# Start-up loads of the first group and of the small constants re-ordered and split by tile, and the maximum over each x1 group taken in one reduction

A Trainium2 kernel in raw Bass, reviewed for correctness before it was run.

## The reference

~~~python
import numpy as np
import jax
import jax.numpy as jnp
def _softmax(x, axis=-1):
    return jax.nn.softmax(x, axis=axis)
def _gelu(x):
    return jax.nn.gelu(x, approximate=True)
def _silu(x):
    return jax.nn.silu(x)
def _sigmoid(x):
    return jax.nn.sigmoid(x)
def _layernorm(x, axis=-1, eps=1e-05):
    m = jnp.mean(x, axis=axis, keepdims=True)
    v = jnp.var(x, axis=axis, keepdims=True)
    return (x - m) / jnp.sqrt(v + eps)
def _scatter_add(tgt, idx, src, axis=0):
    return tgt.at[idx].add(src)
def _segment_sum(src, seg, n):
    return jax.ops.segment_sum(src, seg, n)
kernel_name = 'mk_flamingo_gated_d1_seqx_r2_54b98f'
def setup_inputs(seed: int=0):
    np.random.seed(seed)
    _w = jnp.asarray
    def _rec_inputs():
        import jax
        import jax.numpy as jnp
        _rk = jax.random.key(seed)
        x = -0.0002928 + 1 * jax.random.normal(jax.random.fold_in(_rk, 1), (32, 256, 512), jnp.float32)
        _lenS = 256 - jax.random.randint(jax.random.fold_in(_rk, 7), (32,), 0, max(1, 256 // 4) + 1, jnp.int32)
        _lenS2 = 256 - jax.random.randint(jax.random.fold_in(_rk, 8), (32,), 0, max(1, 256 // 4) + 1, jnp.int32)
        _ctx_1024P = jax.random.normal(jax.random.fold_in(_rk, 11), (32, 16, 512), jnp.float32)
        _ctx_1024c = jax.random.dirichlet(jax.random.fold_in(_rk, 511), 0.3 * jnp.ones((16,), jnp.float32), (32, 256))
        _ctx_1024t = jnp.einsum('bsk,bkd->bsd', _ctx_1024c, _ctx_1024P)
        _ctx_1024t = _ctx_1024t * jax.lax.rsqrt(jnp.mean(jnp.square(_ctx_1024t)) + 1e-12) * 0.953939
        ctx_1024 = -1.39393e-06 + 0.999914 * (_ctx_1024t + 0.3 * jax.random.normal(jax.random.fold_in(_rk, 611), (32, 256, 512), jnp.float32))
        _g = jax.random.normal(jax.random.fold_in(_rk, 9001), (2, 1), jnp.float32)
        _g = jnp.sign(_g) * jnp.maximum(jnp.abs(_g), 1.0) + (_g == 0) * 1.0
        g_xattn = _g[0]
        g_ffn = _g[1]
        return (x, ctx_1024, g_xattn, g_ffn)
    x, ctx_1024, g_xattn, g_ffn = _rec_inputs()
    def _L0_xattn_setup():
        import jax, jax.numpy as jnp
        import numpy as np
        HEADS = 16
        def _mha(query, key, value, Wq, bq, Wk, bk, Wv, bv, Wo, bo):
            B, S, D = query.shape
            dk = D // HEADS
            def proj(x, W, b):
                y = jnp.einsum('bsd,ed->bse', x, W) + b
                return y.reshape(B, S, HEADS, dk).transpose(0, 2, 1, 3)
            q = proj(query, Wq, bq)
            k = proj(key, Wk, bk)
            v = proj(value, Wv, bv)
            scores = jnp.einsum('bhqd,bhkd->bhqk', q, k) / jnp.sqrt(jnp.asarray(dk, q.dtype))
            p = jax.nn.softmax(scores, axis=-1)
            x = jnp.einsum('bhqk,bhkd->bhqd', p, v)
            x = x.transpose(0, 2, 1, 3).reshape(B, S, D)
            return jnp.einsum('bsd,ed->bse', x, Wo) + bo
        key = jax.random.key(seed)
        ks = jax.random.split(key, 8)
        B, S, D = (2, 1024, 512)
        scale = 1.0 / np.sqrt(D)
        return {'query': jax.random.normal(ks[0], (B, S, D), jnp.float32), 'key': jax.random.normal(ks[1], (B, S, D), jnp.float32), 'value': jax.random.normal(ks[2], (B, S, D), jnp.float32), 'Wq': jax.random.normal(ks[3], (D, D), jnp.float32) * scale, 'bq': jnp.zeros((D,), jnp.float32), 'Wk': jax.random.normal(ks[4], (D, D), jnp.float32) * scale, 'bk': jnp.zeros((D,), jnp.float32), 'Wv': jax.random.normal(ks[5], (D, D), jnp.float32) * scale, 'bv': jnp.zeros((D,), jnp.float32), 'Wo': jax.random.normal(ks[6], (D, D), jnp.float32) * scale, 'bo': jnp.zeros((D,), jnp.float32)}
    _L0_xattn_all = _L0_xattn_setup()
    _L0_xattn_in = {k: v for k, v in _L0_xattn_all.items() if k in ('Wq', 'bq', 'Wk', 'bk', 'Wv', 'bv', 'Wo', 'bo')}
    del _L0_xattn_all
    def _L0_ffn_setup():
        import jax, jax.numpy as jnp
        import numpy as np
        QMAX = 127.0
        def _ste_round(v):
            return v + jax.lax.stop_gradient(jnp.round(v) - v)
        def _act_fake_quant(x, clip_factor):
            scale = jax.nn.sigmoid(clip_factor) * jnp.max(jnp.abs(x)) / QMAX
            return jnp.clip(_ste_round(x / scale), -QMAX - 1.0, QMAX) * scale
        def _weight_fake_quant(w):
            scale = jnp.max(jnp.abs(w), axis=1, keepdims=True) / QMAX
            return jnp.clip(_ste_round(w / scale), -QMAX - 1.0, QMAX) * scale
        key = jax.random.key(seed)
        k1, k2, k3, k4 = jax.random.split(key, 4)
        B, S, H, I = (8, 4096, 512, 1408)
        return {'x': jax.random.normal(k1, (B, S, H), dtype=jnp.float32), 'clip_x': jnp.full((1,), 4.0, dtype=jnp.float32), 'clip_down': jnp.full((1,), 4.0, dtype=jnp.float32), 'w_gate': jax.random.normal(k2, (I, H), dtype=jnp.float32) * 0.02, 'w_up': jax.random.normal(k3, (I, H), dtype=jnp.float32) * 0.02, 'w_down': jax.random.normal(k4, (H, I), dtype=jnp.float32) * 0.02}
    _L0_ffn_all = _L0_ffn_setup()
    _L0_ffn_in = {k: v for k, v in _L0_ffn_all.items() if k in ('clip_x', 'clip_down', 'w_gate', 'w_up', 'w_down')}
    del _L0_ffn_all
    return {'x': x, 'ctx_1024': ctx_1024, 'g_xattn': g_xattn, 'g_ffn': g_ffn, 'L0_xattn_Wq': _L0_xattn_in['Wq'], 'L0_xattn_bq': _L0_xattn_in['bq'], 'L0_xattn_Wk': _L0_xattn_in['Wk'], 'L0_xattn_bk': _L0_xattn_in['bk'], 'L0_xattn_Wv': _L0_xattn_in['Wv'], 'L0_xattn_bv': _L0_xattn_in['bv'], 'L0_xattn_Wo': _L0_xattn_in['Wo'], 'L0_xattn_bo': _L0_xattn_in['bo'], 'L0_ffn_clip_x': _L0_ffn_in['clip_x'], 'L0_ffn_clip_down': _L0_ffn_in['clip_down'], 'L0_ffn_w_gate': _L0_ffn_in['w_gate'], 'L0_ffn_w_up': _L0_ffn_in['w_up'], 'L0_ffn_w_down': _L0_ffn_in['w_down']}
def reference(x, ctx_1024, g_xattn, g_ffn, L0_xattn_Wq, L0_xattn_bq, L0_xattn_Wk, L0_xattn_bk, L0_xattn_Wv, L0_xattn_bv, L0_xattn_Wo, L0_xattn_bo, L0_ffn_clip_x, L0_ffn_clip_down, L0_ffn_w_gate, L0_ffn_w_up, L0_ffn_w_down):
    import jax
    import jax.numpy as jnp
    def _L0_xattn_ref(query, key, value, Wq, bq, Wk, bk, Wv, bv, Wo, bo):
        import jax, jax.numpy as jnp
        import numpy as np
        HEADS = 16
        def _mha(query, key, value, Wq, bq, Wk, bk, Wv, bv, Wo, bo):
            B, S, D = query.shape
            dk = D // HEADS
            def proj(x, W, b):
                y = jnp.einsum('bsd,ed->bse', x, W) + b
                return y.reshape(B, S, HEADS, dk).transpose(0, 2, 1, 3)
            q = proj(query, Wq, bq)
            k = proj(key, Wk, bk)
            v = proj(value, Wv, bv)
            scores = jnp.einsum('bhqd,bhkd->bhqk', q, k) / jnp.sqrt(jnp.asarray(dk, q.dtype))
            p = jax.nn.softmax(scores, axis=-1)
            x = jnp.einsum('bhqk,bhkd->bhqd', p, v)
            x = x.transpose(0, 2, 1, 3).reshape(B, S, D)
            return jnp.einsum('bsd,ed->bse', x, Wo) + bo
        return _mha(query, key, value, Wq, bq, Wk, bk, Wv, bv, Wo, bo)
    def _L0_ffn_ref(x, clip_x, clip_down, w_gate, w_up, w_down):
        import jax, jax.numpy as jnp
        import numpy as np
        QMAX = 127.0
        def _ste_round(v):
            return v + jax.lax.stop_gradient(jnp.round(v) - v)
        def _act_fake_quant(x, clip_factor):
            scale = jax.nn.sigmoid(clip_factor) * jnp.max(jnp.abs(x)) / QMAX
            return jnp.clip(_ste_round(x / scale), -QMAX - 1.0, QMAX) * scale
        def _weight_fake_quant(w):
            scale = jnp.max(jnp.abs(w), axis=1, keepdims=True) / QMAX
            return jnp.clip(_ste_round(w / scale), -QMAX - 1.0, QMAX) * scale
        xq = _act_fake_quant(x, clip_x[0])
        gate = jnp.einsum('bsh,ih->bsi', xq, _weight_fake_quant(w_gate))
        up = jnp.einsum('bsh,ih->bsi', xq, _weight_fake_quant(w_up))
        h = _act_fake_quant(jax.nn.silu(gate) * up, clip_down[0])
        return jnp.einsum('bsi,hi->bsh', h, _weight_fake_quant(w_down))
    x = x + jnp.tanh(g_xattn[0]) * _L0_xattn_ref(_layernorm(x, axis=-1), ctx_1024, ctx_1024, L0_xattn_Wq, L0_xattn_bq, L0_xattn_Wk, L0_xattn_bk, L0_xattn_Wv, L0_xattn_bv, L0_xattn_Wo, L0_xattn_bo)
    x = x + jnp.tanh(g_ffn[0]) * _L0_ffn_ref(_layernorm(x, axis=-1), L0_ffn_clip_x, L0_ffn_clip_down, L0_ffn_w_gate, L0_ffn_w_up, L0_ffn_w_down)
    return x
_drawn_inputs = setup_inputs
def setup_inputs(seed=0):
    import zlib
    import numpy as np
    out = dict(_drawn_inputs(seed))
    spreads = {'L0_xattn_bq': (0.0, 0.44),
     'L0_xattn_bk': (0.0, 0.8),
     'L0_xattn_bv': (0.0, 0.1),
     'L0_xattn_bo': (0.0, 0.1)}
    factors = {}
    for name, (base, spread) in spreads.items():
        noise = np.random.default_rng([zlib.crc32(name.encode()), seed]).standard_normal(out[name].shape)
        drawn = base * np.exp(spread * noise) if base else spread * noise
        out[name] = jnp.asarray(drawn.astype(out[name].dtype))
    for name, factor in factors.items():
        out[name] = (out[name] * factor).astype(out[name].dtype)
    return out
~~~

## The kernel before

This version passed the check below.

Parts that the change does not touch are left out, as marked.

~~~python
from contextlib import ExitStack
import concourse.bass as bass
from concourse import mybir
F32 = mybir.dt.float32
F16 = mybir.dt.float16
I32 = mybir.dt.int32
BF16 = mybir.dt.bfloat16
ALU = mybir.AluOpType
ACT = mybir.ActivationFunctionType
AX_X = mybir.AxisListType.X
RMAX = bass.bass_isa.ReduceOp.max
P = 128
WS = 16.0
QMAX = 127.0
MAGIC = 1.5 * 2.0 ** 23
EPS = 1e-5
NEWTON = 3
RSQRT_BITS = 1597463007.0
HIST = ("hi", "lo")
def gated_block_kernel(nc, x, ctx, g_xattn, g_ffn, Wq, bq, Wk, bk, Wv, bv, Wo, bo,
                       clip_x, clip_down, w_gate, w_up, w_down, out):
    B, S, D = x.shape
    I = w_gate.shape[0]
    H = 16
    DK = D // H
    G = 2 * S
    NG = B * S // G
    NT = G // P
    KC = D // P
    HPC = P // DK
    IC = I // P
    KH = S // P
    NU = H * 2 // 2
    NGR = NU // 2
    assert G == 512 and KC == 4 and NT == 4 and I % P == 0 and KH == 2
    SC = WS * WS
    STK = 6 * 16
    xg = x.rearrange("b s d -> (b s) d").rearrange("(g t p) d -> g p t d", t=NT, p=P)
    cg = ctx.rearrange("b s d -> (b s) d").rearrange("(g t p) d -> g p t d", t=NT, p=P)
    og = out.rearrange("b s d -> (b s) d").rearrange("(g t p) d -> g p t d", t=NT, p=P)
    h_dram = nc.dram_tensor("h_spill", [NG, P, IC * G], F32, kind="Internal").ap()
    qk_dram = nc.dram_tensor("qk_spill", [KC, P, 4, G], F16, kind="Internal").ap()
    wgu_dram = nc.dram_tensor("wgu_turned", [P, 2 * (w_gate.shape[0] // P), x.shape[2]], BF16, kind="Internal").ap()
    wd_dram = nc.dram_tensor("wd_turned", [P, w_gate.shape[0] // P, x.shape[2]], BF16, kind="Internal").ap()
    es = ExitStack()
    with es:
        sem_names = {}
        def sem(name):
            return es.enter_context(nc.semaphore(name))
        def alloc(stack, name, shape, dt):
            return stack.enter_context(nc.sbuf_tensor(name, shape, dt))
# ... lines 52 to 56 left out
        rstd2 = alloc(es, "rstd2", [P, NG * NT], F32)
        amax2 = alloc(es, "amax2", [P, NG * NT], F32)
        wsc = alloc(es, "wsc", [P, 2 * IC + KC], F32)
        winv = alloc(es, "winv", [P, 2 * IC + KC], F32)
        small = alloc(es, "small", [P, 64], F32)
        def col(k):
            return small[:, k:k + 1]
        (GX, GF, CX, CD, TGX, TGX256, TGF, M1, M1A, SIGX, SIGD, SX, INVX, M2, M2A, SH, INVH,
         CDN, EX, ED, EX1, ED1, S1, S2, TGX16, SPARE, SPARE2) = range(27)
        p1 = ExitStack()
        xbuf = alloc(p1, "xbuf", [P, NT, D], F32)
        cbuf = alloc(p1, "cbuf", [P, NT, D], F32)
        xh = alloc(p1, "xh", [P, NT, D], F16)
# ... lines 70 to 83 left out
        xres = alloc(p1, "xres", [P, NT, D], F32)
        ndev = alloc(p1, "ndev", [P, NT, D], F32)
        tgbo = alloc(p1, "tgbo", [P, D], F32)
        bvr = alloc(p1, "bvr", [P, 2, KC, P], F16)
        bqk = alloc(p1, "bqk", [P, 3, KC], F32)
        bst = alloc(p1, "bst", [P, NT, 6], F32)
        mv = alloc(p1, "mv", [P, NT, 2], F32)
# ... lines 91 to 125 left out
        pbs = [es.enter_context(nc.psum_tensor(f"bank{n}", [P, 512], F32)) for n in range(4, 8)]
        spair = [es.enter_context(nc.psum_tensor(f"spair{n}", [P, 2, 512], F32)) for n in range(2)]
# ... lines 128 to 131 left out
        ident_ready = sem("ident_ready")
        small_in = sem("small_in")
        bias_in = sem("bias_in")
        tanh_done = sem("tanh_done")
        const_done = sem("const_done")
# ... lines 137 to 143 left out
        w_copied_s = sem("w_copied_s")
        x_in = sem("x_in")
        c_in = sem("c_in")
        x_stats = sem("x_stats")
# ... lines 148 to 175 left out
        norm_done = sem("norm_done")
        o_hi = sem("o_hi")
        o_lo = sem("o_lo")
        v_mm = sem("v_mm")
        v_ready = sem("v_ready")
        o_mm = sem("o_mm")
        res_in = sem("res_in")
        res_bias = sem("res_bias")
        x1_ready = sem("x1_ready")
        x1_stored = sem("x1_stored")
        x1_stats = sem("x1_stats")
        x1_mv = sem("x1_mv")
        x1_rstd = sem("x1_rstd")
        x1_dev = sem("x1_dev")
        x1_max = sem("x1_max")
        x1_ends = sem("x1_ends")
        x1_far = sem("x1_far")
        exp_part = sem("exp_part")
        x1_top_half = sem("x1_top_half")
        warm = sem("warm")
        m1_spread = sem("m1_spread")
        x0_mm = sem("x0_mm")
        bv_hi = sem("bv_hi")
        bv_lo = sem("bv_lo")
        bo_mm = sem("bo_mm")
        bo_ready = sem("bo_ready")
        fw_in = sem("fw_in")
        fw_max = sem("fw_max")
        fw_scale = sem("fw_scale")
        fw_inv = sem("fw_inv")
        fw_round = sem("fw_round")
        fw_top = sem("fw_top")
        fw_int = sem("fw_int")
        fw_turned = sem("fw_turned")
        fw_out = sem("fw_out")
        gate_up_in = sem("gate_up_in")
        down_in = sem("down_in")
# ... lines 213 to 258 left out
        pr_parts = pr_flat[:, NT * D:2 * NT * D].bitcast(F16)
        w_buf = (xres[:, :, :], ndev[:, :, :], v[:, :, :], pr_flat[:, 0:NT * D].rearrange("p (t d) -> p t d", t=NT))
        w_hb = (oh[:, :, :], pr_parts[:, 0:NT * D].rearrange("p (t d) -> p t d", t=NT))
        w_lb = (ol[:, :, :], pr_parts[:, NT * D:2 * NT * D].rearrange("p (t d) -> p t d", t=NT))
# ... lines 263 to 266 left out
        NPAIR = IC
        NPIECE = NPAIR + KC
        def piece_cols(k):
            return (2 * k, 2 * k + 2) if k < NPAIR else (2 * IC + k - NPAIR, 2 * IC + k - NPAIR + 1)
        def piece_loads(k):
            return 32 * min(k + 1, NPAIR) + 16 * max(k + 1 - NPAIR, 0)
        def piece_turns(k):
            return 32 * min(k + 1, NPAIR) + 48 * max(k + 1 - NPAIR, 0)
        def piece_rounds(k):
            return 2 * min(k + 1, NPAIR) + max(k + 1 - NPAIR, 0)
        def piece_tile(buf, a):
            return buf[:, a * D:a * D + D]
# ... lines 279 to 282 left out
        KEPT = 6
        NS = NG - KEPT
        ORDER = [NG - 6, NG - 5, NG - 2, NG - 1, NG - 4, NG - 3]
        hq = [w[:, :, :].rearrange("p t d -> p (t d)") for w in (wgT, wuT)]
        KEPT_H = [hk[:, :], yh[:, :], hb[:, 0, :], hb[:, 1, :], hres[:, 0, :], hres[:, 1, :]]
        def h_place(n, par):
            return KEPT_H[ORDER.index(n)] if isinstance(n, int) and n >= NS else hb[:, par, :]
        RING = [KEPT_H[0]] + KEPT_H[2:]
        def h_read(m):
            return KEPT_H[m] if m < KEPT else RING[(m - KEPT) % len(RING)]
        PIECES = [(0, 2), (2, 6), (6, IC)]
# ... lines 294 to 307 left out
        def chunk_side(i, g):
            return (g % KC, g // KC) if i == 0 else (g // 2, g % 2)
        def halves_of(i, c):
            return KC + c + 1 if i == 0 else i * 8 + 2 * c + 2
        LAST = NG - 1
        def chunk_batch(j, g):
            return (g % KC, g // KC) if j == LAST else (g // 2, g % 2)
        def x1_bank(j, t):
            return pj[t % 2] if j == LAST else pj[t % 3]
        def score_place(j, u):
            return 2 if j == LAST and u < 12 and u % 3 == 2 else u % 3 if j == LAST and u < 12 else u % 2
        def score_bank(j, u, a):
            k = score_place(j, u)
            return pj[a][:, :] if k == 2 else spair[k][:, a, :]
        def pv_bank(j, g):
            return pj[2] if j == LAST and g % 2 == 1 else obank
        @block.sync
        def _(sp):
            sp.dma_start(xbuf[:, :, :], xg[0]).then_inc(x_in, 16)
            sp.dma_start(small[:, GX:GX + 1], g_xattn.partition_broadcast(P)).then_inc(small_in, 16)
            sp.dma_start(small[:, GF:GF + 1], g_ffn.partition_broadcast(P)).then_inc(small_in, 16)
            sp.dma_start(small[:, CX:CX + 1], clip_x.partition_broadcast(P)).then_inc(small_in, 16)
            sp.dma_start(small[:, CD:CD + 1], clip_down.partition_broadcast(P)).then_inc(small_in, 16)
            sp.dma_start(w_buf[0], w_nat[0]).then_inc(w_in[0], 16)
            sp.dma_start(w_buf[1], w_nat[1]).then_inc(w_in[1], 16)
            sp.dma_start(cbuf[:, :, :], cg[0]).then_inc(c_in, 16)
            for m in range(2, 4):
                sp.dma_start(w_buf[m], w_nat[m]).then_inc(w_in[m], 16)
            def load_x(n):
                wait(sp, x_hi, n * NT, alone=True)
                wait(sp, x_lo, n * NT, alone=True)
                sp.dma_start(xbuf[:, :, :], xg[n]).then_inc(x_in, 16)
            def load_c(n):
                wait(sp, c_hi, n * NT, alone=True)
                wait(sp, c_lo, n * NT, alone=True)
                sp.dma_start(cbuf[:, :, :], cg[n]).then_inc(c_in, 16)
            def turn_x(n):
                wait(sp, qk_mm, n * 8 if n != 1 else KC)
                for t in range(NT):
                    for s, (part, done) in enumerate(((xh, x_hi), (xl, x_lo))):
                        wait(sp, done, n * NT + t + 1, alone=True)
                        sp.dma_start_transpose(xT[:, :, s, t * P:t * P + P], part[:, t, :]).then_inc(xT_in, 16)
            def turn_c(n, par):
                wait(sp, qk_mm, n * 8 - 8, alone=True)
                wait(sp, v_mm, n * NT - NT, alone=True)
                for t in range(NT):
                    for s, (part, done) in enumerate(((ch, c_hi), (cl, c_lo))):
# ... lines 355 to 374 left out
            def load_res(j):
                wait(sp, x1_stored, j * 16, alone=True)
                wait(sp, x1_dev, j * NT, alone=True)
                sp.dma_start(xres[:, :, :], xg[j]).then_inc(res_in, 16)
            def store_x1(j):
                wait(sp, x1_ready, j * NT + NT, alone=True)
# ... lines 381 to 479 left out
            def turn_f(n, par):
                wait(sp, gu_mm, (n - 1) * 2 * IC)
                for half in range(2):
                    wait(sp, f_int, 2 * n + half)
                    for t in (2 * half, 2 * half + 1):
                        sp.dma_start_transpose(xqT[:, par, :, t * P:t * P + P], xq[:, t, :]).then_inc(f_dma, 16)
            for n in range(NS):
# ... lines 487 to 528 left out
        def _(pool):
# ... lines 530 to 542 left out
            def low_x(n, t):
                wait(pool, x_hi, n * NT + t + 1)
                wait(pool, xT_in, n * 128)
                pool.tensor_tensor(xl[:, t, :], xbuf[:, t, :], xh[:, t, :], ALU.subtract).then_inc(x_lo, 1)
            def root(n, which):
                dst, done = ((rstd, x_rstd), (r2, x1_rstd))[which]
# ... lines 549 to 573 left out
            def residual(j, t):
                wait(pool, res_in, j * 16 + 16)
                pool.tensor_tensor(xres[:, t, :], xres[:, t, :], tgbo[:, :], ALU.add).then_inc(res_bias, 1)
            def x1_rstds(j):
                root(j, 1)
# ... lines 579 to 625 left out
        def _(act):
            def constants():
                act.wait_ge(small_in, 64)
                act.activation(small[:, TGX:TGX + 1], small[:, GX:GX + 1], ACT.Tanh).then_inc(tanh_done, 1)
                act.activation(small[:, TGF:TGF + 1], small[:, GF:GF + 1], ACT.Tanh).then_inc(tanh_done, 1)
                act.activation(small[:, EX:EX + 1], small[:, CX:CX + 1], ACT.Exp, scale=-1.0).then_inc(sig_exp, 1)
                act.activation(small[:, ED:ED + 1], small[:, CD:CD + 1], ACT.Exp, scale=-1.0).then_inc(sig_exp, 1)
            def high_c(n, t):
                if t == 0:
# ... lines 635 to 637 left out
            def high_x(n, t):
                wait(act, x_norm, n * NT + t + 1)
                if t == 0:
                    wait(act, xT_in, n * 128)
                act.activation(xh[:, t, :], xbuf[:, t, :], ACT.Copy).then_inc(x_hi, 1)
            def qk_high(i, g):
                c, w = chunk_side(i, g)
                wait(act, qk_mm, i * 8 + g + 1)
                wait(act, spilled[c], i * 16)
                act.activation(parts[:, c, 2 * w, :], pj[(g + 1) % 3][:, :], ACT.Identity,
                               bias=bqk[:, w, c:c + 1]).then_inc(qk_hi, 1)
            def v_copy(i, t):
                wait(act, v_mm, i * NT + t + 1)
# ... lines 651 to 654 left out
                k = score_place(j, u)
                if k == 2:
                    for a in range(2):
                        act.activation(pr[:, u % 4, a, :, :].rearrange("p b q -> p (b q)"), pj[a][:, :], ACT.Exp,
                                       scale=1.0 / (SC * float(DK) ** 0.5)).then_inc((exp_part, exp_done)[a], 1)
                    return
                act.activation(pr[:, u % 4, :, :, :].rearrange("p a b q -> p (a b q)"),
                               spair[k][:, :, :].rearrange("p a q -> p (a q)"), ACT.Exp,
                               scale=1.0 / (SC * float(DK) ** 0.5)).then_inc(exp_done, 1)
            def o_high(j, g):
                c, b = chunk_batch(j, g)
                wait(act, norm_done, j * NGR + g + 1)
                wait(act, v_mm, j * NT + NT)
                act.activation(oh[:, c, b * S:b * S + S], o32[:, g % 4, :], ACT.Copy).then_inc(o_hi, 1)
            def mT_copy(i):
                wait(act, mT_mm, i + 1)
                wait(act, mrow_in, i * 16)
                act.activation(mT[:, :], obank[0:H * 2 * KH, 0:P], ACT.Copy, scale=-1.0 / SC).then_inc(mT_ready, 1)
            act.dma_start(bqk[:, 0, :], bq.rearrange("(c p) -> p c", p=P), allow_slow_non_contiguous=True).then_inc(bias_in, 16)
            act.dma_start(bqk[:, 1, :], bk.rearrange("(c p) -> p c", p=P), allow_slow_non_contiguous=True).then_inc(bias_in, 16)
            act.dma_start(bqk[:, 2, :], bv.rearrange("(c p) -> p c", p=P), allow_slow_non_contiguous=True).then_inc(bias_in, 16)
            act.dma_start(tgbo[:, :], bo.partition_broadcast(P)).then_inc(bias_in, 16)
            def w_high(m):
                act.wait_ge(w_in[m], 16)
                wait(act, w_turned, 4 * m - 4)
                act.activation(w_hb[m % 2], w_buf[m], ACT.Copy, scale=WS).then_inc(w_hi, 1)
            def w_copy(u):
                wait(act, w_turned, u + 1)
                act.activation(wT[u // KC][:, u % KC, :, :].rearrange("p a e -> p (a e)"), w_bank(u).bitcast(F16),
                               ACT.Copy).then_inc(w_copied_s, 1)
            def x0_copy(t):
                wait(act, x0_mm, t + 1)
                act.activation(x0_place(t), x0_turned(t), ACT.Copy).then_inc(xT_in, 32)
            for t in range(NT):
                high_x(0, t)
            w_high(0)
            x0_copy(1)
            w_high(1)
            x0_copy(3)
            for t in range(NT):
# ... lines 695 to 719 left out
            def piece_round(k, a):
# ... lines 721 to 723 left out
                part = piece_tile(wf, a) if k < NPAIR else wf[:, :]
                at = piece_cols(k)[0] + (a if k < NPAIR else 0)
                act.activation(part, part, ACT.Identity, scale=winv[:, at:at + 1],
                               bias=small[:, S1:S1 + 1]).then_inc(fw_round, 1)
            def body(i, j, nxt):
# ... lines 729 to 767 left out
            def x_spread(n, r, par, t):
                if t == 0:
                    wait(act, f_in[par], r * 16 + 16)
                at = bass.ds(n * NT + t, 1)
                act.activation(x2[:, par, t, :], x2[:, par, t, :], ACT.Identity, scale=rstd2[:, at],
                               bias=shift2[:, at]).then_inc(f_norm, 1)
            def x_scale(n, par, t):
                wait(act, f_norm, n * NT + t + 1)
# ... lines 776 to 815 left out
        def _(dve):
# ... lines 817 to 819 left out
            def constants():
                dve.wait_ge(tanh_done, 2)
                dve.wait_ge(bias_in, 64)
                dve.tensor_scalar(small[:, TGX256:TGX256 + 1], small[:, TGX:TGX + 1], 1.0 / SC, None,
                                  ALU.mult).then_inc(const_done, 1)
                dve.tensor_scalar(tgbo[:, :], tgbo[:, :], small[:, TGX:TGX + 1], None, ALU.mult).then_inc(const_done, 1)
                dve.tensor_scalar(bqk[:, 0:2, :], bqk[:, 0:2, :], WS, None, ALU.mult).then_inc(const_done, 1)
                dve.tensor_scalar(small[:, TGX16:TGX16 + 1], small[:, TGX:TGX + 1], 1.0 / WS, None, ALU.mult).then_inc(const_done, 1)
                dve.wait_ge(sig_exp, 2)
# ... lines 829 to 832 left out
                    dve.reciprocal(small[:, b:b + 1], small[:, a:a + 1]).then_inc(const_done, 1)
            def weight_parts(m):
                dve.wait_ge(w_hi, m + 1)
                wait(dve, w_turned, 4 * m - 4)
                dve.scalar_tensor_tensor(out=w_lb[m % 2], in0=w_buf[m], scalar=WS,
                                         in1=w_hb[m % 2], op0=ALU.mult, op1=ALU.subtract).then_inc(w_lo, 1)
            def w_copy(u):
                wait(dve, w_turned, u + 1)
                dve.tensor_copy(wT[u // KC][:, u % KC, :, :].rearrange("p a e -> p (a e)"),
                                w_bank(u).bitcast(F16)).then_inc(w_copied_v, 1)
            def guess(n, which):
                src, moments = ((mv, x_mv), (mv2, x1_mv))[which]
                wait(dve, moments, n * NT + NT)
                dve.tensor_scalar(ve[:, which, :], src[:, :, 1], EPS, None, ALU.add).then_inc(var_eps[which], 1)
                wait(dve, var_eps[which], n + 1)
                dve.tensor_scalar(rt[:, which, :].bitcast(I32), ve[:, which, :].bitcast(I32), -0.5, RSQRT_BITS,
                                  ALU.mult, ALU.add).then_inc(guessed[which], 1)
            def x_tile_stats(n, t):
                wait(dve, x_in, n * 16 + 16)
                dve.bn_stats(bst[:, t, :], xbuf[:, t, :]).then_inc(x_stats, 1)
            def x_moments(n):
                for t in range(NT):
                    wait(dve, x_stats, n * NT + t + 1, alone=True)
                    dve.bn_aggr(mv[:, t, :], bst[:, t, :]).then_inc(x_mv, 1)
                guess(n, 0)
            def x_prep_stats(n):
                for t in range(NT):
                    x_tile_stats(n, t)
                x_moments(n)
            def x_norm_tile(n, t):
                if t == 0:
                    wait(dve, x_rstd, n + 1)
                    wait(dve, x_mv, n * NT + NT)
                dve.tensor_scalar(xbuf[:, t, :], xbuf[:, t, :], mv[:, t, 0:1], rstd[:, t:t + 1],
                                  ALU.subtract, ALU.mult).then_inc(x_norm, 1)
            def x_prep_norm(n):
                for t in range(NT):
                    x_norm_tile(n, t)
            def qk_low(i, g):
                c, w = chunk_side(i, g)
                wait(dve, qk_hi, i * 8 + g + 1)
                dve.scalar_tensor_tensor(out=parts[:, c, 2 * w + 1, :], in0=pj[(g + 1) % 3][:, :], scalar=bqk[:, w, c:c + 1],
                                         in1=parts[:, c, 2 * w, :], op0=ALU.add, op1=ALU.subtract).then_inc(qk_lo, 1)
            def norm(j, g):
# ... lines 877 to 889 left out
            def key_max(i, u):
                c, b, half = u // 4, (u // 2) % 2, u % 2
                h = HPC * c + 2 * half
                wait(dve, max_mm, i * NU + u + 1)
                dve.tensor_reduce(mx[:, h:h + 2, b, :], spair[u % 2][:, :, :].rearrange("p a (q k) -> p a q k", q=KH),
                                  AX_X, ALU.max).then_inc(max_done, 1)
            def value_bias():
                for c in range(KC):
                    dve.tensor_scalar(bvr[:, 0, c, :], ones32[:, :], bqk[:, 2, c:c + 1], None, ALU.mult).then_inc(bv_hi, 1)
                for c in range(KC):
                    wait(dve, bv_hi, c + 1)
                    dve.scalar_tensor_tensor(out=bvr[:, 1, c, :], in0=ones32[:, :], scalar=bqk[:, 2, c:c + 1],
                                             in1=bvr[:, 0, c, :], op0=ALU.mult, op1=ALU.subtract).then_inc(bv_lo, 1)
            def output_bias():
                wait(dve, bo_mm, 1)
                dve.scalar_tensor_tensor(out=tgbo[:, :], in0=obank[:, :], scalar=small[:, TGX16:TGX16 + 1], in1=tgbo[:, :],
                                         op0=ALU.mult, op1=ALU.add).then_inc(bo_ready, 1)
            def x1_tile(j, t):
# ... lines 908 to 912 left out
            def x1_tile_stats(j, t):
                wait(dve, x1_ready, j * NT + t + 1)
                dve.bn_stats(bst2[:, t, :], xres[:, t, :]).then_inc(x1_stats, 1)
            def x1_measure(j):
                for t in range(NT):
                    wait(dve, x1_stats, j * NT + t + 1, alone=True)
                    dve.bn_aggr(mv2[:, t, :], bst2[:, t, :]).then_inc(x1_mv, 1)
                guess(j, 1)
            def x1_shifts(j):
                wait(dve, x1_rstd, j + 1)
                wait(dve, x1_mv, j * NT + NT)
                at = bass.ds(j * NT, NT)
                dve.scalar_tensor_tensor(out=shift2[:, at], in0=mv2[:, :, 0], scalar=-1.0, in1=r2[:, :],
                                         op0=ALU.mult, op1=ALU.mult)
                dve.tensor_copy(rstd2[:, at], r2[:, :])
            def x1_spread(j, t):
                dve.tensor_scalar(ndev[:, t, :], xres[:, t, :], mv2[:, t, 0:1], r2[:, t:t + 1],
                                  ALU.subtract, ALU.mult).then_inc(x1_dev, 1)
            def x1_top(j, half):
                at = bass.ds(j * NT + 2 * half, 2)
                wait(dve, x1_dev, j * NT + 2 * half + 2)
                op = dve.tensor_reduce(amax2[:, at], ndev[:, 2 * half:2 * half + 2, :], AX_X, ALU.max,
                                       apply_absolute_value=True)
                op.then_inc(x1_top_half if half == 0 else x1_max, 1)
            def x1_tile_ends(t):
                wait(dve, x1_ready, LAST * NT + t + 1)
                dve.tensor_reduce(xends[:, 0, t:t + 1], xres[:, t, :], AX_X, ALU.max).then_inc(x1_ends, 1)
                dve.tensor_reduce(xends[:, 1, t:t + 1], xres[:, t, :], AX_X, ALU.min).then_inc(x1_ends, 1)
            def x1_far_ends():
                wait(dve, x1_ends, 2 * NT)
                wait(dve, x1_mv, LAST * NT + NT)
                dve.tensor_tensor(xends[:, 0, :], xends[:, 0, :], mv2[:, :, 0], ALU.subtract).then_inc(x1_far, 1)
                dve.tensor_tensor(xends[:, 1, :], mv2[:, :, 0], xends[:, 1, :], ALU.subtract).then_inc(x1_far, 1)
                wait(dve, x1_far, 2)
                dve.tensor_tensor(xends[:, 0, :], xends[:, 0, :], xends[:, 1, :], ALU.max).then_inc(x1_far, 1)
            def x1_top_last():
                wait(dve, x1_far, 3)
                wait(dve, x1_rstd, LAST + 1)
                dve.tensor_tensor(amax2[:, LAST * NT:NG * NT], xends[:, 0, :], r2[:, :], ALU.mult).then_inc(x1_max, 1)
            def piece_max(k):
                a, b = piece_cols(k)
                wait(dve, fw_in, piece_loads(k))
                src = wf[:, 0:2 * D].rearrange("p (t d) -> p t d", d=D) if k < NPAIR else wf[:, :]
                dve.tensor_reduce(wsc[:, a:b], src, AX_X, ALU.max, apply_absolute_value=True).then_inc(fw_max, 1)
            def piece_scale(k):
                a, b = piece_cols(k)
# ... lines 959 to 962 left out
            def piece_int(k):
# ... lines 964 to 967 left out
                wait(dve, fw_top, k + 1)
                dve.tensor_scalar(wi[:, 0:n], wi[:, 0:n], -QMAX - 1.0, None, ALU.max).then_inc(fw_int, 1)
            x_prep_stats(0)
            def x0_copy(t):
# ... lines 972 to 1005 left out
            def body(i, j, before, nxt):
                if i is not None:
                    qk_low(i, 0)
                    qk_low(i, 1)
                if before is not None:
                    x1_shifts(before)
                for g in range(NGR - 1):
                    norm(j, g)
                    if i is not None and g + 2 < 8:
                        qk_low(i, g + 2)
                    if nxt is not None:
                        if g < 2:
                            x_tile_stats(nxt, 2 * g)
                            x_tile_stats(nxt, 2 * g + 1)
                        if g == 1:
                            x_moments(nxt)
                        if g >= 3:
                            x_norm_tile(nxt, g - 3)
                    if before is not None:
                        if g < 2:
                            x1_spread(before, 2 * g)
                            x1_spread(before, 2 * g + 1)
                        if g in (1, 3):
                            x1_top(before, g // 2)
                    if i is not None:
                        if g == 3:
                            piece_max(j)
                            piece_scale(j)
                        if g == (6 if j < NPAIR else 5):
                            piece_int(j)
                    else:
                        if g == 3:
                            wait(dve, fw_scale, NPIECE)
                            for c in range(KC):
                                dve.tensor_scalar(diag[:, c, :], id32[:, :], wsc[:, 2 * IC + c:2 * IC + c + 1], None,
                                                  ALU.mult).then_inc(diag_ready, 1)
                if i is not None:
                    key_max(i, 0)
                    key_max(i, 1)
                norm(j, NGR - 1)
                if i is not None:
                    for u in range(2, 10):
# ... lines 1048 to 1061 left out
                        x1_tile_stats(j, t)
                    x1_measure(j)
                else:
                    for t in range(NT):
                        x1_tile(j, t)
                        x1_tile_stats(j, t)
                        if t < 2:
                            x1_tile_ends(t)
                    x1_measure(j)
                    for t in range(2, NT):
                        x1_tile_ends(t)
                    x1_far_ends()
            body(1, 0, None, 2)
            for i in range(2, NG):
                body(i, i - 1, i - 2, i + 1 if i + 1 < NG else None)
            body(None, NG - 1, NG - 2, None)
            x1_top_last()
            dve.wait_ge(x1_max, NG)
            dve.wait_ge(x1_top_half, NG - 1)
            dve.tensor_reduce(small[:, M1:M1 + 1], amax2[:, :], AX_X, ALU.max).then_inc(m1_part, 1)
            dve.wait_ge(m1_part, 1)
            dve.wait_ge(diag_mm, 1)
            dve.tensor_scalar(diag[:, 0, :], id32[:, :], small[:, M1:M1 + 1], None, ALU.mult).then_inc(m1_part, 1)
            x1_shifts(NG - 1)
            dve.wait_ge(m1_spread, 1)
            dve.tensor_reduce(small[:, M1A:M1A + 1], pj[2][:, 0:P], AX_X, ALU.max).then_inc(m1_all, 1)
            dve.wait_ge(const_done, 8)
            dve.wait_ge(m1_all, 1)
            dve.tensor_scalar(small[:, SX:SX + 1], small[:, M1A:M1A + 1], small[:, SIGX:SIGX + 1], 1.0 / QMAX,
                              ALU.mult, ALU.mult).then_inc(sc_step, 1)
            dve.wait_ge(sc_step, 1)
            dve.reciprocal(small[:, INVX:INVX + 1], small[:, SX:SX + 1]).then_inc(sc_step, 1)
            dve.tensor_scalar(gsc[:, :, :], wsc[:, 0:2 * IC].rearrange("p (m t) -> p m t", m=2), small[:, SX:SX + 1], None,
                              ALU.mult).then_inc(sc_step, 1)
            dve.wait_ge(sc_step, 3)
            def first_ints():
                for t in range(NT):
                    wait(dve, f_round, t + 1)
                    if t < NT - 1:
                        dve.tensor_scalar(xq[:, t, :], x2[:, 0, t, :], MAGIC, QMAX, ALU.subtract,
                                          ALU.min).then_inc(f_tile_top, 1)
                        wait(dve, f_tile_top, t + 1)
                        dve.tensor_scalar(xq[:, t, :], xq[:, t, :], -QMAX - 1.0, None, ALU.max).then_inc(f_tile_int, 1)
                    else:
                        dve.tensor_scalar(xq[:, t, :], x2[:, 0, t, :], MAGIC, QMAX, ALU.subtract,
                                          ALU.min).then_inc(f_top, 2)
                        wait(dve, f_top, 2)
                        dve.tensor_scalar(xq[:, t, :], xq[:, t, :], -QMAX - 1.0, None, ALU.max).then_inc(f_int, 1)
                wait(dve, f_turned, 2)
                dve.tensor_copy(xqT[:, 0, 2:4, :].rearrange("p a e -> p (a e)"), pj[1][:, :].bitcast(BF16)).then_inc(f_ready, 1)
            def f_limit(n, par, half, first=False):
                if half == 0:
                    if first:
                        wait(dve, f_turned, 2)
                    else:
                        wait(dve, f_dma, (n - 1) * 64)
                wait(dve, f_round, n * NT + 2 * half + 2)
                part = slice(2 * half, 2 * half + 2)
                dve.tensor_scalar(xq[:, part, :], x2[:, par, part, :], MAGIC, QMAX, ALU.subtract,
                                  ALU.min).then_inc(f_top, 1)
            def f_floor(n, half):
                wait(dve, f_top, n * 2 + half + 1)
                part = slice(2 * half, 2 * half + 2)
                dve.tensor_scalar(xq[:, part, :], xq[:, part, :], -QMAX - 1.0, None, ALU.max).then_inc(f_int, 1)
            def h_tile(n, par, t):
                k = par * IC + t
# ... lines 1128 to 1132 left out
            def h_measure(n, par, t):
                wait(dve, h_done, n * IC + t + 1)
                dve.tensor_reduce(amaxh[:, bass.ds(n * IC + t, 1)], h_place(n, par)[:, t * G:t * G + G], AX_X,
                                  ALU.max, apply_absolute_value=True).then_inc(h_max, 1)
            def group(n, par, r, nxt, first=False):
                wait(dve, h_out[par], r * 16)
# ... lines 1139 to 1158 left out
            dve.wait_ge(h_max, NG * IC)
            dve.tensor_reduce(small[:, M2:M2 + 1], amaxh[:, :], AX_X, ALU.max).then_inc(m2_part, 1)
            dve.wait_ge(m2_all, 1)
            dve.tensor_scalar(small[:, SH:SH + 1], small[:, M2A:M2A + 1], small[:, SIGD:SIGD + 1], 1.0 / QMAX,
# ... lines 1163 to 1168 left out
            def h_quant(n, par):
# ... lines 1170 to 1172 left out
                wait(dve, ht_done, n + 1)
                dve.tensor_scalar(hq[par], hq[par], -QMAX - 1.0, None, ALU.max).then_inc(hq_ready, 1)
            def y_tile(m, t):
                wait(dve, d_mm, m * NT + t + 1)
# ... lines 1177 to 1179 left out
            for k, (a, b) in enumerate(PIECES):
# ... lines 1181 to 1186 left out
                dve.tensor_scalar(part, part, -QMAX - 1.0, None,
                                  ALU.max).then_inc(hq_ready if last else hq_first, 1)
            for m in range(NG):
                if m + 1 < NG:
# ... lines 1191 to 1194 left out
        def _(pe):
# ... lines 1196 to 1224 left out
            def three(dst, pairs, first=0, end=KC):
# ... lines 1226 to 1231 left out
                return last
            def qk(i, g, par, before=None, part=None):
                c, w = chunk_side(i, g)
                src = (xT, cT[:, par, :, :, :])[w]
# ... lines 1236 to 1242 left out
                if g >= 3:
                    wait(pe, qk_lo, i * 8 + g - 2)
                elif before is not None:
                    wait(pe, x1_ready, before * NT + 2 + g)
                elif i > 0:
                    wait(pe, v_ready, i * NT)
# ... lines 1249 to 1304 left out
            def score(j, u):
                (c, b), half = chunk_batch(j, u // 2), u % 2
                if u == 0:
                    wait(pe, mrow_in, j * 16 + 16)
                if b == 0 and half == 0:
                    wait(pe, stacked[c], (j + 1) * STK)
                if j == LAST and u == 2:
# ... lines 1312 to 1319 left out
                for a in range(2):
                    h = HPC * c + 2 * half + a
                    for kh in range(KH):
                        last = pe.matmul(score_bank(j, u, a)[:, kh * S:kh * S + S],
# ... lines 1324 to 1326 left out
            def pv(j, g):
# ... lines 1328 to 1341 left out
                for ones in (False, True):
                    for kh in range(KH):
                        for a in range(HPC):
                            h = HPC * c + a
                            at = S if ones else 0
                            last = pe.matmul(bank[DK * a:DK * a + DK, at:at + S],
                                             onesP[:, :] if ones else v[:, 2 * b + kh, DK * h:DK * h + DK],
# ... lines 1349 to 1377 left out
            pe.wait_ge(stack_ready, 2)
            def body(i, j, par, before):
                if j == 0:
                    turn_max(0)
# ... lines 1382 to 1490 left out
_INS = ['x', 'ctx_1024', 'g_xattn', 'g_ffn', 'L0_xattn_Wq', 'L0_xattn_bq', 'L0_xattn_Wk', 'L0_xattn_bk',
        'L0_xattn_Wv', 'L0_xattn_bv', 'L0_xattn_Wo', 'L0_xattn_bo', 'L0_ffn_clip_x', 'L0_ffn_clip_down',
        'L0_ffn_w_gate', 'L0_ffn_w_up', 'L0_ffn_w_down']
def kernel(**inputs):
# ... lines 1495 to 1500 left out
    for name in _INS:
        a = _np.ascontiguousarray(inputs[name])
        arrays[f"in_{name}_dram"] = a
        args.append(nc.dram_tensor(f"in_{name}_dram", a.shape, _mybir.dt.from_np(a.dtype), kind="ExternalInput").ap())
    shape = _np.shape(inputs['x'])
    out = nc.dram_tensor("out_0_dram", shape, _mybir.dt.float32, kind="ExternalOutput").ap()
# ... lines 1507 to 1510 left out
~~~

## The change

The kernel should begin its first layernorm statistics sooner: the first x group is loaded as four tile-sized DMAs at the head of the SP queue, and each `bn_stats` waits only for its own tile. The small gate, clip and bias loads move behind the weight and context loads on the same queue, which frees the scalar engine's queue at the start. Separately, the two half reductions of `ndev` become one reduction over all four tiles, run later in the body, so VectorE issues fewer instructions and one semaphore goes away.

~~~diff
--- before.py
+++ after.py
@@ -190,9 +190,8 @@
         x1_max = sem("x1_max")
         x1_ends = sem("x1_ends")
         x1_far = sem("x1_far")
         exp_part = sem("exp_part")
-        x1_top_half = sem("x1_top_half")
         warm = sem("warm")
         m1_spread = sem("m1_spread")
         x0_mm = sem("x0_mm")
         bv_hi = sem("bv_hi")
@@ -322,18 +321,23 @@
         def pv_bank(j, g):
             return pj[2] if j == LAST and g % 2 == 1 else obank
         @block.sync
         def _(sp):
-            sp.dma_start(xbuf[:, :, :], xg[0]).then_inc(x_in, 16)
-            sp.dma_start(small[:, GX:GX + 1], g_xattn.partition_broadcast(P)).then_inc(small_in, 16)
-            sp.dma_start(small[:, GF:GF + 1], g_ffn.partition_broadcast(P)).then_inc(small_in, 16)
-            sp.dma_start(small[:, CX:CX + 1], clip_x.partition_broadcast(P)).then_inc(small_in, 16)
-            sp.dma_start(small[:, CD:CD + 1], clip_down.partition_broadcast(P)).then_inc(small_in, 16)
+            for t in range(NT):
+                sp.dma_start(xbuf[:, t, :], xg[0][:, t, :]).then_inc(x_in, 16)
             sp.dma_start(w_buf[0], w_nat[0]).then_inc(w_in[0], 16)
             sp.dma_start(w_buf[1], w_nat[1]).then_inc(w_in[1], 16)
             sp.dma_start(cbuf[:, :, :], cg[0]).then_inc(c_in, 16)
             for m in range(2, 4):
                 sp.dma_start(w_buf[m], w_nat[m]).then_inc(w_in[m], 16)
+            sp.dma_start(small[:, GX:GX + 1], g_xattn.partition_broadcast(P)).then_inc(small_in, 16)
+            sp.dma_start(small[:, GF:GF + 1], g_ffn.partition_broadcast(P)).then_inc(small_in, 16)
+            sp.dma_start(small[:, CX:CX + 1], clip_x.partition_broadcast(P)).then_inc(small_in, 16)
+            sp.dma_start(small[:, CD:CD + 1], clip_down.partition_broadcast(P)).then_inc(small_in, 16)
+            sp.dma_start(bqk[:, 0, :], bq.rearrange("(c p) -> p c", p=P), allow_slow_non_contiguous=True).then_inc(bias_in, 16)
+            sp.dma_start(bqk[:, 1, :], bk.rearrange("(c p) -> p c", p=P), allow_slow_non_contiguous=True).then_inc(bias_in, 16)
+            sp.dma_start(bqk[:, 2, :], bv.rearrange("(c p) -> p c", p=P), allow_slow_non_contiguous=True).then_inc(bias_in, 16)
+            sp.dma_start(tgbo[:, :], bo.partition_broadcast(P)).then_inc(bias_in, 16)
             def load_x(n):
                 wait(sp, x_hi, n * NT, alone=True)
                 wait(sp, x_lo, n * NT, alone=True)
                 sp.dma_start(xbuf[:, :, :], xg[n]).then_inc(x_in, 16)
@@ -669,12 +673,8 @@
             def mT_copy(i):
                 wait(act, mT_mm, i + 1)
                 wait(act, mrow_in, i * 16)
                 act.activation(mT[:, :], obank[0:H * 2 * KH, 0:P], ACT.Copy, scale=-1.0 / SC).then_inc(mT_ready, 1)
-            act.dma_start(bqk[:, 0, :], bq.rearrange("(c p) -> p c", p=P), allow_slow_non_contiguous=True).then_inc(bias_in, 16)
-            act.dma_start(bqk[:, 1, :], bk.rearrange("(c p) -> p c", p=P), allow_slow_non_contiguous=True).then_inc(bias_in, 16)
-            act.dma_start(bqk[:, 2, :], bv.rearrange("(c p) -> p c", p=P), allow_slow_non_contiguous=True).then_inc(bias_in, 16)
-            act.dma_start(tgbo[:, :], bo.partition_broadcast(P)).then_inc(bias_in, 16)
             def w_high(m):
                 act.wait_ge(w_in[m], 16)
                 wait(act, w_turned, 4 * m - 4)
                 act.activation(w_hb[m % 2], w_buf[m], ACT.Copy, scale=WS).then_inc(w_hi, 1)
@@ -847,9 +847,9 @@
                 wait(dve, var_eps[which], n + 1)
                 dve.tensor_scalar(rt[:, which, :].bitcast(I32), ve[:, which, :].bitcast(I32), -0.5, RSQRT_BITS,
                                   ALU.mult, ALU.add).then_inc(guessed[which], 1)
             def x_tile_stats(n, t):
-                wait(dve, x_in, n * 16 + 16)
+                wait(dve, x_in, n * 16 + 64 if n > 0 else t * 16 + 16)
                 dve.bn_stats(bst[:, t, :], xbuf[:, t, :]).then_inc(x_stats, 1)
             def x_moments(n):
                 for t in range(NT):
                     wait(dve, x_stats, n * NT + t + 1, alone=True)
@@ -927,14 +927,13 @@
                 dve.tensor_copy(rstd2[:, at], r2[:, :])
             def x1_spread(j, t):
                 dve.tensor_scalar(ndev[:, t, :], xres[:, t, :], mv2[:, t, 0:1], r2[:, t:t + 1],
                                   ALU.subtract, ALU.mult).then_inc(x1_dev, 1)
-            def x1_top(j, half):
-                at = bass.ds(j * NT + 2 * half, 2)
-                wait(dve, x1_dev, j * NT + 2 * half + 2)
-                op = dve.tensor_reduce(amax2[:, at], ndev[:, 2 * half:2 * half + 2, :], AX_X, ALU.max,
-                                       apply_absolute_value=True)
-                op.then_inc(x1_top_half if half == 0 else x1_max, 1)
+            def x1_top(j):
+                at = bass.ds(j * NT, NT)
+                wait(dve, x1_dev, j * NT + NT)
+                dve.tensor_reduce(amax2[:, at], ndev[:, :, :], AX_X, ALU.max,
+                                  apply_absolute_value=True).then_inc(x1_max, 1)
             def x1_tile_ends(t):
                 wait(dve, x1_ready, LAST * NT + t + 1)
                 dve.tensor_reduce(xends[:, 0, t:t + 1], xres[:, t, :], AX_X, ALU.max).then_inc(x1_ends, 1)
                 dve.tensor_reduce(xends[:, 1, t:t + 1], xres[:, t, :], AX_X, ALU.min).then_inc(x1_ends, 1)
@@ -1024,10 +1023,10 @@
                     if before is not None:
                         if g < 2:
                             x1_spread(before, 2 * g)
                             x1_spread(before, 2 * g + 1)
-                        if g in (1, 3):
-                            x1_top(before, g // 2)
+                        if g == 4:
+                            x1_top(before)
                     if i is not None:
                         if g == 3:
                             piece_max(j)
                             piece_scale(j)
@@ -1076,9 +1075,8 @@
                 body(i, i - 1, i - 2, i + 1 if i + 1 < NG else None)
             body(None, NG - 1, NG - 2, None)
             x1_top_last()
             dve.wait_ge(x1_max, NG)
-            dve.wait_ge(x1_top_half, NG - 1)
             dve.tensor_reduce(small[:, M1:M1 + 1], amax2[:, :], AX_X, ALU.max).then_inc(m1_part, 1)
             dve.wait_ge(m1_part, 1)
             dve.wait_ge(diag_mm, 1)
             dve.tensor_scalar(diag[:, 0, :], id32[:, :], small[:, M1:M1 + 1], None, ALU.mult).then_inc(m1_part, 1)
~~~

## The check

The check is the build for the chip, then a run in the instruction-level simulator with its race detector on. The run must end, and the outputs must be finite and agree with the reference within bounds. The ways it can end:

A. it passes
B. a data race: two accesses to the same memory (SBUF, PSUM or DRAM) that nothing orders, a PSUM bank conflict among them
C. a semaphore race: a wait that different increments can meet, or an increment or clear that is not ordered with a wait and can change what the wait sees
D. deadlock or hang: instructions wait on each other for ever, whether the build finds the cycle, the simulator stops, or the run times out
E. NaN or inf turns up in an output or on the way
F. wrong values: finite, but they differ from the reference by more than the check allows
G. a read of memory that was never written or still holds another tile's data, or an access out of bounds
H. the build refuses the kernel: no space, an operand or instruction that the hardware rules do not allow, or a check of the builder such as low-precision accumulation
I. the chip stops the program with an error

## The review, before the run

**`x_in` on the first group (least trusted).** SP now issues, with no wait between them, `sp.dma_start(xbuf[:, t, :], xg[0][:, t, :]).then_inc(x_in, 16)` for t = 0..3. All four are in flight together and all four raise one semaphore.

VectorE waits with `wait(dve, x_in, n * 16 + 64 if n > 0 else t * 16 + 16)`, so at 16, 32, 48 and 64. Only the wait at 64 names a unique set of increments. The value 16 can come from tile 0 alone, from tile 1 alone, or from a mix of partial completions.

The Trainium skill, "DMA: Bandwidth & Descriptors", states that a DMA's increments come from up to 16 engines that finish independently. It adds that completion is not FIFO for one issuing engine, and that two DMAs in flight on one semaphore can pass a wait before the first has landed. Sharing the SP queue is therefore no order.

Nothing else orders `dve.bn_stats(bst[:, t, :], xbuf[:, t, :])` for t = 0, 1, 2 after the DMA of its tile. If increments mix, `bn_stats` reads a tile still being written.

The old code had one DMA and one wait at 16, which was exact. The rest of the kernel keeps that discipline:
- The weight loads use `w_in[m]`, one semaphore for each load in flight.
- `f_in[par]` and `h_out[par]` are split by parity, and `spilled[c]` by chunk.
- `small_in` and `bias_in` are shared by four DMAs, but are waited on only at the total of 64.

The new waits at 16, 32 and 48 are the only partial waits on a shared DMA semaphore in the code shown. The doubt is whether the detector treats equal-shaped DMAs of one queue as ordered. If it does, the version passes.

**`x_in` on later groups.** After group 0 the count is 64, and each `load_x(n)` adds 16. Group 1 waits for 80 and group 15 for 304, both exact. `load_x(n)` waits for `x_hi` and `x_lo` at `n * NT`. These follow normalisation, which needs all four `x_mv`, so no first-group load is then in flight. Safe.

**Moved constant loads.** `small_in` still gets 4 × 16 = 64 against `act.wait_ge(small_in, 64)`. `bias_in` still gets 64 against `dve.wait_ge(bias_in, 64)`. The SP instructions ahead of them in the block have no waits, so later issue cannot close a cycle. Destinations, dtypes and `allow_slow_non_contiguous` are unchanged, and both queues are HWDGE. Safe.

**`x1_top` merged.** NU = 16 and NGR = 8, so `for g in range(NGR - 1)` covers 0..6 and `g == 4` is reached once per body. The four `x1_spread` calls run at g = 0 and 1. The reduction waits `x1_dev` at `j * NT + NT`, the same value as the old second half. The next write of `ndev` is the next body's `x1_spread`, on the same engine and later, behind VectorE's own waits in `norm` (such as `sums_turned`) that come after the reduction, as before. `load_res` protects `xres` through `x1_dev`, which still counts four per group.

**`x1_max` count.** `before` runs from 0 to 14, giving 15 increments. `x1_top_last` adds one, so `dve.wait_ge(x1_max, NG)` at 16 is met exactly. The dropped `x1_top_half` wait covered halves that the single reduction now covers. All 64 columns of `amax2` are written.

**Shapes and numerics.** `xg[0][:, t, :]` is [128, 512], matching `xbuf[:, t, :]`. The reduction takes [128, 4, 512] to [128, 4]. A maximum does not depend on its grouping, so no value changes.

**PSUM and space.** No bank or allocation changes; one semaphore fewer.

Chances: A 0.25, B 0.08, C 0.59, D 0.02, E 0.01, F 0.02, G 0.01, H 0.01, I 0.01.

Forecast: C

## The result

The version failed with a semaphore race.

~~~text
SemaphoreRace: DVE (I-6618) waits for semaphore $118 x_in >= 16, which can be met by SP (I-52) (incremented it to 16) and also by SP (I-55) (incremented it to 64): on hardware the wait may pass after either.
~~~

## The repair

A later version passed the same check. Against the failing version:

~~~diff
--- before.py
+++ after.py
@@ -136,18 +136,19 @@
         const_done = sem("const_done")
         stack_ready = sem("stack_ready")
         w_in = [sem(f"w_in{n}") for n in range(4)]
         ones_ready = sem("ones_ready")
         w_hi = sem("w_hi")
         w_lo = sem("w_lo")
         w_turned = sem("w_turned")
         w_copied_v = sem("w_copied_v")
         w_copied_s = sem("w_copied_s")
+        x0_in = [sem(f"x0_in{t}") for t in range(NT)]
         x_in = sem("x_in")
         c_in = sem("c_in")
         x_stats = sem("x_stats")
         x_mv = sem("x_mv")
         x_rstd = sem("x_rstd")
         var_eps = [sem("x_var_eps"), sem("x1_var_eps")]
         guessed = [sem("x_rstd_guessed"), sem("x1_rstd_guessed")]
         newton = [sem("x_newton"), sem("x1_newton")]
         x_norm = sem("x_norm")
@@ -317,19 +318,19 @@
             return 2 if j == LAST and u < 12 and u % 3 == 2 else u % 3 if j == LAST and u < 12 else u % 2
         def score_bank(j, u, a):
             k = score_place(j, u)
             return pj[a][:, :] if k == 2 else spair[k][:, a, :]
         def pv_bank(j, g):
             return pj[2] if j == LAST and g % 2 == 1 else obank
         @block.sync
         def _(sp):
             for t in range(NT):
-                sp.dma_start(xbuf[:, t, :], xg[0][:, t, :]).then_inc(x_in, 16)
+                sp.dma_start(xbuf[:, t, :], xg[0][:, t, :]).then_inc(x0_in[t], 16)
             sp.dma_start(w_buf[0], w_nat[0]).then_inc(w_in[0], 16)
             sp.dma_start(w_buf[1], w_nat[1]).then_inc(w_in[1], 16)
             sp.dma_start(cbuf[:, :, :], cg[0]).then_inc(c_in, 16)
             for m in range(2, 4):
                 sp.dma_start(w_buf[m], w_nat[m]).then_inc(w_in[m], 16)
             sp.dma_start(small[:, GX:GX + 1], g_xattn.partition_broadcast(P)).then_inc(small_in, 16)
             sp.dma_start(small[:, GF:GF + 1], g_ffn.partition_broadcast(P)).then_inc(small_in, 16)
             sp.dma_start(small[:, CX:CX + 1], clip_x.partition_broadcast(P)).then_inc(small_in, 16)
             sp.dma_start(small[:, CD:CD + 1], clip_down.partition_broadcast(P)).then_inc(small_in, 16)
@@ -842,19 +843,22 @@
                                 w_bank(u).bitcast(F16)).then_inc(w_copied_v, 1)
             def guess(n, which):
                 src, moments = ((mv, x_mv), (mv2, x1_mv))[which]
                 wait(dve, moments, n * NT + NT)
                 dve.tensor_scalar(ve[:, which, :], src[:, :, 1], EPS, None, ALU.add).then_inc(var_eps[which], 1)
                 wait(dve, var_eps[which], n + 1)
                 dve.tensor_scalar(rt[:, which, :].bitcast(I32), ve[:, which, :].bitcast(I32), -0.5, RSQRT_BITS,
                                   ALU.mult, ALU.add).then_inc(guessed[which], 1)
             def x_tile_stats(n, t):
-                wait(dve, x_in, n * 16 + 64 if n > 0 else t * 16 + 16)
+                if n == 0:
+                    wait(dve, x0_in[t], 16)
+                else:
+                    wait(dve, x_in, n * 16)
                 dve.bn_stats(bst[:, t, :], xbuf[:, t, :]).then_inc(x_stats, 1)
             def x_moments(n):
                 for t in range(NT):
                     wait(dve, x_stats, n * NT + t + 1, alone=True)
                     dve.bn_aggr(mv[:, t, :], bst[:, t, :]).then_inc(x_mv, 1)
                 guess(n, 0)
             def x_prep_stats(n):
                 for t in range(NT):
                     x_tile_stats(n, t)
~~~

## Which parts matter

Each of these was run through the same check:

- only the part of the repair at lines 145 to 145 (from `x_in = sem("x_in")`) of the failing version: failed with a semaphore race, as before
- the repair without its part at lines 326 to 326 (from `sp.dma_start(xbuf[:, t, :], xg[0][:, t, :]).then_inc(x_in, 16)`) of the failing version: deadlocked ("DeadlockException: Deadlock detected! / simulate(): machine quiescent with 32 timeline(s) still parked — deadlock: /   core 0 I-11036: parked on SemWait { wait: SyncWait { sync_type: semaphore, id: 134, ant_name: Some("x_hi"), wait_mode: sem_ge_imm, wait_value: Some(1), wait_reg: None }, receive_overhead_ns: 12 }")
- the repair without its part at lines 851 to 851 (from `wait(dve, x_in, n * 16 + 64 if n > 0 else t * 16 + 16)`) of the failing version: deadlocked ("DeadlockException: Deadlock detected! / simulate(): machine quiescent with 32 timeline(s) still parked — deadlock: /   core 0 I-11036: parked on SemWait { wait: SyncWait { sync_type: semaphore, id: 134, ant_name: Some("x_hi"), wait_mode: sem_ge_imm, wait_value: Some(1), wait_reg: None }, receive_overhead_ns: 12 }")

## Why

The fault is a pair of lines. SP loads the first group with four DMAs on one semaphore: `sp.dma_start(xbuf[:, t, :], xg[0][:, t, :]).then_inc(x_in, 16)` for t = 0..3. VectorE then waits at partial totals: `wait(dve, x_in, n * 16 + 64 if n > 0 else t * 16 + 16)`, which for n = 0 gives 16, 32, 48 and 64.

SP waits for nothing between the four DMAs, so all four can be in flight together. Each adds 16, for a total of 64. The code intends "16 means tile 0 has landed", but a count does not say which DMA raised it.

The message matches this. The first-group wait with the value 16 is the one for tile 0. The checker names two SP instructions that can meet it, I-52, which took `x_in` to 16, and I-55, which took it to 64. Those two values are the first and the last step of a four-DMA total. If early increments of the later DMAs fill the count on hardware, the same wait passes while tile 0 may not have landed. The Trainium skill's DMA page says that two DMAs in flight on one semaphore can pass a wait before the first has landed, so use of one SP queue does not exclude this.

The waits at 32 and 48 are ambiguous in the same way by arithmetic, but the message names only the one at 16. The wait at 64 needs all four DMAs. The later waits, 80 for group 1 up to 304 for group 15, were exact totals.

The repair gives each tile its own semaphore, in three coupled parts:
- `x0_in = [sem(f"x0_in{t}") for t in range(NT)]` declares them. This part alone failed with the same semaphore race, since nothing used them.
- `.then_inc(x0_in[t], 16)` moves the increments. Without this part, `wait(dve, x0_in[t], 16)` has no increment anywhere and the run deadlocked.
- `wait(dve, x0_in[t], 16)` moves the waits, and `wait(dve, x_in, n * 16)` drops the 64 that no longer arrives. Without this part the run also deadlocked.

The last deadlock follows from code order. In the code shown, VectorE's first-group statistics come first and wait for `x_in >= 16`. The only `x_in` increments left in the code shown are in `load_x(n)`, which SP issues only after `wait(sp, x_hi, n * NT, alone=True)`. ScalarE raises `x_hi` in `high_x` after `x_norm`, and `x_norm` follows the statistics. So VectorE waits for SP, and SP waits, through ScalarE, for VectorE. Both deadlock messages show an instruction parked on `x_hi >= 1`, which is downstream of the stalled statistics. `low_x` for tile 0 on the Pool engine has such a wait, but some code is left out, so the parked instruction is not identified.

This is a cure. Each `x0_in[t]` has one DMA, and 16 is its full count. One wait at 64 for all four tiles should also be exact, at the cost of the early start; not run.

The repair leaves the moved `small_in` and `bias_in` loads and the merged `x1_top` as they were, and that version passed. They have nothing to do with the fault. The evidence does not settle why the checker paired I-52 with I-55 rather than with one of the DMAs between.

## On a chip

It could do harm on a chip: `bn_stats` could read part of a tile of `xbuf` before its load has landed, and the first group's layernorm statistics could then be wrong. This rests on the Trainium skill's page "DMA: Bandwidth & Descriptors", which reports stale reads on trn2 in one test program whose in-flight DMAs shared a semaphore; no chip run of this kernel is shown.

## The review in hindsight

The review was right, in cause and in letter. The deciding step was to set the four waits, "16, 32, 48 and 64", beside four DMAs in flight on one semaphore, and to conclude "Only the wait at 64 names a unique set of increments." It also compared this with the kernel's own habit of one semaphore for each load in flight, `w_in[m]`, which is the form the repair took.

It left one doubt open, "whether the detector treats equal-shaped DMAs of one queue as ordered". The run settled that for this wait: the checker does not take the increments of these loads on `x_in` as ordered. Its safe verdicts on the moved constant loads, on `x1_top` and on the `x1_max` count fit the repaired version, which keeps all of them and passed. No real flaw is visible.

## What to carry to other kernels

When one load is split into several DMAs so that a consumer can start early, check every wait against every DMA that may be in flight on that semaphore. A wait below the total of the DMAs in flight together identifies no particular DMA, even when all are issued in order on one queue. Give each piece its own semaphore, with no second DMA in flight on it, or wait for the full total of all the DMAs that can be in flight on the shared one. When increments move to another semaphore, move the waits and re-base the remaining counts in the same change; here either half without the other deadlocked.
